# A change to a kernel

A Trainium2 kernel in raw Bass. Each change is traced through the code before it is run; then its result is given, and at the end why.

## The inputs

From the reference program:

~~~python
kernel_name = 'mk_perceiver_d1_seqx_r2_d7e19f'
~~~

The reference program's inputs, by name, type and shape:

~~~text
x: float32 [64, 32, 2048]
ctx_4096: float32 [64, 257, 2048]
L0_attn_Wq: float32 [2048, 64, 32]
L0_attn_bq: float32 [64, 32]
L0_attn_Wk: float32 [2048, 64, 1]
L0_attn_bk: float32 [64, 1]
L0_attn_Wv: float32 [2048, 64, 1]
L0_attn_bv: float32 [64, 1]
L0_ffn_weight_q3: int32 [131072, 32]
L0_ffn_weight_ranges: float16 [131072, 2]
L0_ffn_bias: float16 [2048]
~~~

## The kernel

This version passes the check below. Parts that the changes do not touch are left out, as marked.

~~~python
# ... lines 1 to 10 stand in the diff
P = 128
EPS = 1e-5
LO = 2048.0
def wait(eng, sem, value):
    if isinstance(value, int) and value <= 0:
# ... lines 16 to 19 left out
def at(eng, value):
    return value if isinstance(value, int) else eng.snap(value)
def late(i, turns):
    return not isinstance(i, int) or i >= turns
# ... lines 24 to 30 left out
def build(nc, x, ctx_kv, Wq, bq, Wk, bk, Wv, bv, q3, ranges, bias, out):
    B, Q, D = x.shape
    K = ctx_kv.shape[1]
    DH, H = Wq.shape[1], Wq.shape[2]
    NB = P // Q
    NT = B // NB
    DC = D // P
    KC = K // P
    DB = D // 512
    CPB = 512 // P
    NW = 3 * DH
    GROUP = q3.shape[1]
    G = D // GROUP
    assert K == KC * P + 1 and D == DH * H and NT % 2 == 0
    x_tok = x.rearrange("b q d -> (b q) d")
    out_tok = out.rearrange("b q d -> (b q) d")
    x2_dram = nc.dram_tensor("x2_scratch", (B * Q, D), F32).ap()
    with ExitStack() as ctx:
        def sb(name, shape, dt):
            return ctx.enter_context(nc.sbuf_tensor(name, shape, dt))
        def sem(name):
            return ctx.enter_context(nc.semaphore(name))
# ... lines 53 to 61 stand in the diff
    link(nc.gpsimd.tensor_tensor(v, stats[:, 1:2], eps, ALU.add))
    link(nc.gpsimd.tensor_tensor(y, v, minus_half, ALU.pow))
    link(nc.gpsimd.tensor_tensor(a, y, y, ALU.mult))
    link(nc.gpsimd.tensor_tensor(a, a, v, ALU.mult))
    link(nc.gpsimd.tensor_tensor(a, a, minus_half, ALU.mult))
    link(nc.gpsimd.tensor_tensor(a, a, three_halves, ALU.add))
    link(nc.gpsimd.tensor_tensor(r, y, a, ALU.mult))
    link(nc.gpsimd.tensor_tensor(a, stats[:, 0:1], r, ALU.mult))
    return nc.gpsimd.tensor_tensor(nb, a, minus_one, ALU.mult)
# ... lines 71 to 87 stand in the diff
            return ctx.enter_context(nc.sbuf_tensor(name, shape, dt))
        def psum(name, shape):
# ... lines 90 to 112 stand in the diff
        mv2 = sb("mv2", [P, 2])
        nf1 = sb("nf1", [P, 5])
        nf2 = sb("nf2", [P, 5])
        s_last = sb("s_last", [P, 2])
# ... lines 117 to 127 stand in the diff
        qkv_sums = psum("qkv_sums", [P, 512])
        x_loaded = [sem(f"x_loaded{n}") for n in range(2)]
        last_loaded = [sem(f"last_loaded{n}") for n in range(2)]
        keys_loaded = [sem(f"keys_loaded{n}") for n in range(DB + 1)]
        w_loaded = [sem(f"w_loaded{n}") for n in range(WRING)]
# ... lines 133 to 153 left out
        residual_ready = sem("residual_ready")
# ... lines 155 to 162 left out
        x2_stored = [sem(f"x2_stored{n}") for n in range(2)]
# ... lines 164 to 199 left out
        def _(sp):
            def load_x(i, p, freed=0):
                row0 = at(sp, i * P)
                wait(sp, residual_ready, freed)
                sp.dma_start(xa[:, p, :], x_tok[bass.ds(row0, P), :]).then_inc(x_loaded[p], 16)
            def load_last(i, p):
                batch = [at(sp, i * NB + b) for b in range(NB)]
                wait(sp, residual_ready, i - 1)
# ... lines 208 to 217 left out
            def load_first(i, p):
                batch = [at(sp, i * NB + b) for b in range(NB)]
                wait(sp, pv_filled, i * DB - DB)
                pass_by(sp, sp_passed)
                load_block(i, p, 0, batch)
            def load_others(i, p):
                batch = [at(sp, i * NB + b) for b in range(NB)]
                for n, d in enumerate(PV_ORDER[:-1]):
                    wait(sp, pv_filled, i * DB + (n + 1 - DB))
                    pass_by(sp, sp_passed)
                    load_block(i, p, d, batch)
            def store_x2(m, p):
                row0 = at(sp, m * P)
                wait(sp, x2_ready, m + 1)
                sp.dma_start(x2_dram[bass.ds(row0, P), :], xb[:, p, :]).then_inc(x2_stored[p], 16)
# ... lines 233 to 239 left out
            def tile(i, p):
                if late(i, 2):
                    store_x2(i - 2, p)
                if not isinstance(i, int) or i + 1 < NT:
                    load_others(i + 1, 1 - p)
                if not isinstance(i, int) or i + 2 < NT:
                    load_x(i + 2, p, freed=i + 1)
# ... lines 247 to 256 stand in the diff
                wait(pe, bank_emptied[s], n - 1)
                for j, block_in in enumerate(blocks):
                    mm = nc.tensor.transpose(bank[s][:, j * P:(j + 1) * P], block_in, ident[:])
                mm.then_inc(bank_full[s], 1)
# ... lines 261 to 263 left out
            def turn_chunk(i, p, c):
                block_slot = slot(c // CPB, p)
                if c % CPB == 0:
                    pe.wait_ge(keys_loaded[block_slot], keys_landed(i, p, c // CPB))
                for h in range(2):
                    turn(pair_use(i, c // 2), 2 * (c % 2) + h,
                         [keys[:, block_slot, 2 * h + b, kc, (c % CPB) * P:(c % CPB + 1) * P]
                          for b in range(2) for kc in range(KC)])
            def score_chunk(i, c):
# ... lines 273 to 278 left out
                for b in range(NB):
                    mm = nc.tensor.matmul(scores[b * Q:(b + 1) * Q, 0:K0], xn1T[:, c, b * Q:(b + 1) * Q],
                                          keysT[:, c % 4, b, :], start=(c == 0), stop=(c == DC - 1))
                mm.then_inc(chunk_scored, 1)
            def project(i):
# ... lines 284 to 286 left out
                for c in range(DC):
                    mm = nc.tensor.matmul(qkv_sums[:, 0:NW], xn2T[:, c, :], wqkv[:, c, :],
                                          start=(c == 0), stop=(c == DC - 1))
                mm.then_inc(qkv_done, 1)
# ... lines 291 to 297 left out
            def tile(i, p):
# ... lines 299 to 307 left out
                if isinstance(i, int) and i == 1:
                    pe.wait_ge(w_summed, DC)
# ... lines 310 to 314 left out
                for kc in range(KC):
                    mm = nc.tensor.transpose(scores[:, kc * P:(kc + 1) * P], probs[:, kc * P:(kc + 1) * P],
                                             ident[:])
                mm.then_inc(probsT_done, 1)
                pe.wait_ge(probsT_read, i + 1)
                for n, d in enumerate(PV_ORDER):
                    wait(pe, pv_emptied, i * DB + (n - 1))
                    for kc in range(KC):
                        for b in range(NB):
                            mm = nc.tensor.matmul(pvb[n % 2][b * Q:(b + 1) * Q, :],
# ... lines 325 to 327 left out
                    mm.then_inc(pv_filled, 1)
            pe.wait_ge(consts_ready, CONSTS_READY)
            turn_ahead(0, 0)
            tiles(pe, tile)
            pe.wait_ge(xn2_ready, NT)
# ... lines 333 to 335 left out
        def _(act):
# ... lines 337 to 342 left out
            def exp_slice(m, s):
                act.wait_ge(prod_ready, m * NS + (s + 1))
                nc.scalar.activation(prod[:, s], prod[:, s], ACT.Exp, scale=SCALE).then_inc(exp_ready, 1)
            def empty_chunk(i, c):
                wait(act, chunk_scored, i * DC + (c - 3))
# ... lines 348 to 350 left out
            def tile(i, p):
                for c in range(DC):
# ... lines 353 to 356 left out
                    if c in EXP_AFTER and late(i, 2):
                        exp_slice(i - 2, EXP_AFTER.index(c))
                act.wait_ge(negmax_ready, i + 1)
                wait(act, probsT_done, i)
                nc.scalar.activation(probs[:], scores[:, 0:K0], ACT.Exp, bias=row[:, 1:2],
                                     accum_out=row[:, 2:3]).then_inc(probs_ready, 1)
                nc.scalar.activation(row[:, 3:4], s_last[:, p:p + 1], ACT.Exp, bias=row[:, 1:2]).then_inc(probs_ready, 1)
                if not isinstance(i, int) or i + 1 < NT:
                    empty_tokens(xn1_use(i + 1), xn1T)
                act.wait_ge(probsT_done, i + 1)
                nc.scalar.copy(probsT[:].rearrange("p c n -> p (c n)"), scores[:, 0:K0]).then_inc(probsT_read, 1)
                if not isinstance(i, int) or i + 1 < NT:
                    empty_chunk(i + 1, 0)
                    empty_chunk(i + 1, 1)
            empty_tokens(xn1_use(0), xn1T)
# ... lines 372 to 381 stand in the diff
                dve.wait_ge(x_loaded[p], landed(i, p))
                wait(dve, factors1_ready, i)
                for d in range(DB):
                    nc.vector.bn_stats(bn1[:, d], xa[:, p, d * 512:(d + 1) * 512]).then_inc(bn1_step, 1)
                dve.wait_ge(bn1_step, (i + 1) * DB)
                pass_by(dve, dve_passed)
                nc.vector.bn_aggr(mv1[:], bn1[:].rearrange("p d s -> p (d s)")).then_inc(stats1_ready, 1)
            def normalise(i, factors_ready, xn_ready, target, source, factors):
                dve.wait_ge(factors_ready, i + 1)
                nc.vector.tensor_scalar(target, source, factors[:, 3:4], factors[:, 4:5], ALU.mult,
                                        ALU.add).then_inc(xn_ready, 1)
            def qkv_out(i, p):
                q, k = qkv[:, p, 0:DH], qkv[:, p, DH:2 * DH]
                dve.wait_ge(qkv_done, i)
                nc.vector.tensor_tensor(qkv[:, p], qkv_sums[:, 0:NW], bias_qkv[:], ALU.add).then_inc(qkv_read, 1)
                dve.wait_ge(qkv_read, i)
                nc.vector.tensor_reduce(kext[:, 0:1], k, AX.X, ALU.max).then_inc(ext_step, 1)
                nc.vector.tensor_reduce(kext[:, 1:2], k, AX.X, ALU.min).then_inc(ext_step, 1)
                dve.wait_ge(ext_step, i * 2)
                nc.vector.tensor_scalar(qlow[:], q, kext[:, 1:2], None, ALU.mult).then_inc(top_step, 1)
                dve.wait_ge(top_step, i)
                nc.vector.scalar_tensor_tensor(top[:, p], q, kext[:, 0:1], qlow[:],
                                               ALU.mult, ALU.max).then_inc(top_ready, 1)
            def sum_probs(m, s):
                dve.wait_ge(exp_ready, m * NS + (s + 1))
                nc.vector.tensor_reduce(den[:, s * DS:(s + 1) * DS], prod[:, s], AX.X,
                                        ALU.add).then_inc(den_ready, 1)
            def sum_weighted(m, s):
                dve.wait_ge(weighted_ready, m * NS + (s + 1))
                nc.vector.tensor_reduce(num[:, s * DS:(s + 1) * DS], prod[:, s], AX.X,
                                        ALU.add).then_inc(num_ready, 1)
            def finish_self(m):
                dve.wait_ge(den_ready, m * NS + NS)
                nc.vector.reciprocal(rden[:], den[:]).then_inc(rden_step, 1)
                dve.wait_ge(rden_step, m + 1)
                dve.wait_ge(num_ready, m * NS + NS)
                nc.vector.tensor_tensor(o[:], num[:], rden[:], ALU.mult).then_inc(o_ready, 1)
            def sum_heads(c):
                dve.wait_ge(w_loaded[c % WRING], 16 * (c // WRING + 1))
                nc.vector.tensor_reduce(wqkv[:, c, 0:DH],
                                        wstage[c % WRING].rearrange("p (d h) -> p d h", h=H),
                                        AX.X, ALU.add).then_inc(w_summed, 1)
            def score_last(i, p):
                dve.wait_ge(last_loaded[p], i * (8 * NB) + (16 - 8 * p) * NB)
# ... lines 426 to 429 left out
            def tile(i, p):
# ... lines 431 to 458 left out
                dve.wait_ge(chunk_scored, (i + 1) * DC)
# ... lines 460 to 462 left out
                nc.vector.tensor_scalar(row[:, 1:2], row[:, 0:1], s_last[:, p:p + 1], -1.0, ALU.max,
                                        ALU.mult).then_inc(negmax_ready, 1)
                dve.wait_ge(probs_ready, (i + 1) * 2)
                link(nc.vector.tensor_tensor(row[:, 4:5], row[:, 2:3], row[:, 3:4], ALU.add))
                link(nc.vector.reciprocal(row[:, 5:6], row[:, 4:5]))
                link(nc.vector.tensor_tensor(row[:, 6:7], row[:, 3:4], row[:, 5:6], ALU.mult))
                if late(i, 2):
                    dve.wait_ge(x2_stored[p], landed(i - 2, p))
                nc.vector.scalar_tensor_tensor(xb[:, p, :], last[:, p, :], row[:, 6:7], xa[:, p, :], ALU.mult,
                                               ALU.add).then_inc(residual_ready, 1)
                if isinstance(i, int) and i == 1:
                    qkv_out(i, 0)
                dve.wait_ge(residual_ready, i + 1)
                wait(dve, factors2_ready, i)
                for n, d in enumerate(PV_ORDER):
                    part = xb[:, p, d * 512:(d + 1) * 512]
                    dve.wait_ge(pv_filled, i * DB + (n + 1))
                    nc.vector.scalar_tensor_tensor(part, pvb[n % 2][:], row[:, 5:6], part, ALU.mult,
                                                   ALU.add).then_inc(pv_emptied, 1)
                    dve.wait_ge(pv_emptied, i * DB + (n + 1))
                    nc.vector.bn_stats(bn2[:, d], part).then_inc(bn2_step, 1)
# ... lines 484 to 489 stand in the diff
                    score_last(1, 1)
                dve.wait_ge(last_scored, i + 2 if more else NT)
                normalise(i, factors2_ready, xn2_ready, xn[:], xb[:, p, :], nf2)
            stats1(0, 0)
            normalise(0, factors1_ready, xn1_ready, xn[:], xa[:, 0, :], nf1)
            score_last(0, 0)
            dve.wait_ge(small_loaded, 48)
            nc.vector.tensor_reduce(bias_qkv[:, 0:DH], xb[:, 0, :].rearrange("p (d h) -> p d h", h=H), AX.X,
# ... lines 498 to 511 stand in the diff
                link = chain(pool, step, i * NORM_LINKS)
                pool.wait_ge(stats_ready, i + 1)
                wait(pool, xn_ready, i)
                norm_factors(nc, pool, link, mv, nf, consts).then_inc(factors_ready, 1)
            def product(m, p, s):
                n = m * NS + (s + 1)
                S = prod[:, s]
                nc.gpsimd.tensor_tensor(S, qkv[:, p, s * DS:(s + 1) * DS].unsqueeze(2).broadcast_to((P, DS, DH)),
                                        qkv[:, p, DH:2 * DH].unsqueeze(1).broadcast_to((P, DS, DH)),
                                        ALU.mult).then_inc(outer_step, 1)
                pool.wait_ge(outer_step, n)
                nc.gpsimd.tensor_tensor(S, S, top[:, p, s * DS:(s + 1) * DS].unsqueeze(2)
                                        .broadcast_to((P, DS, DH)), ALU.subtract).then_inc(prod_ready, 1)
            def weigh(m, p, s):
                pool.wait_ge(den_ready, m * NS + (s + 1))
                S = prod[:, s]
                nc.gpsimd.tensor_tensor(S, S, qkv[:, p, 2 * DH:3 * DH].unsqueeze(1).broadcast_to((P, DS, DH)),
                                        ALU.mult).then_inc(weighted_ready, 1)
            def products(m, p, slices):
                pool.wait_ge(top_ready, m + 1)
                for s in slices:
                    product(m, p, s)
            def add_self(m, p):
                pool.wait_ge(o_ready, m + 1)
                rows = xb[:, p, :].rearrange("p (d h) -> p d h", h=H)
                nc.gpsimd.tensor_tensor(rows, rows,
                                        o[:].unsqueeze(2).broadcast_to((P, DH, H)),
                                        ALU.add).then_inc(x2_ready, 1)
# ... lines 540 to 547 left out
            nc.gpsimd.memset(ident[:], 0.0).then_inc(consts_ready, 1)
            for n, value in enumerate(NORM_CONSTS):
                nc.gpsimd.memset(consts[:, n:n + 1], value).then_inc(consts_ready, 1)
            pool.wait_ge(consts_ready, CONSTS_READY - 1)
            nc.gpsimd.affine_select(out=ident[:], in_=ident[:], compare_op=ALU.not_equal, fill=1.0, base=0,
                                    pattern=[[-1, P]], channel_multiplier=1).then_inc(consts_ready, 1)
# ... lines 554 to 559 left out
            def load_w(c):
                wait(pool, w_summed, c - WRING + 1)
                pool.dma_start(wstage[c % WRING], Wq[c * P:(c + 1) * P].rearrange("p d h -> p (d h)")
                               ).then_inc(w_loaded[c % WRING], 16)
            factors(0, norm1_step, mv1, nf1, stats1_ready, factors1_ready, xn1_ready)
            factors(1, norm1_step, mv1, nf1, stats1_ready, factors1_ready, xn1_ready)
            pool.dma_start(wqkv[:, :, DH:2 * DH], Wk.rearrange("(c p) d o -> p c (d o)", p=P)
                           ).then_inc(wkv_loaded, 16)
            pool.dma_start(wqkv[:, :, 2 * DH:3 * DH], Wv.rearrange("(c p) d o -> p c (d o)", p=P)
# ... lines 569 to 573 left out
            for c in range(WRING, DC):
                load_w(c)
            products(0, 0, (0, 1))
            factors(1, norm2_step, mv2, nf2, stats2_ready, factors2_ready, xn2_ready)
            products(0, 0, (2, 3))
            with pool.Fori(1, NT // 2 - 1) as j:
                tile(j * 2, 0)
# ... lines 581 to 609 stand in the diff
        bn3 = sb("bn3", [P, DB, 6])
        mv3 = sb("mv3", [P, 2])
# ... lines 612 to 626 stand in the diff
        small_ready = sem("small_ready")
        bn3_step = sem("bn3_step")
        dve_passed3 = sem("dve_passed3")
        stats3_ready = sem("stats3_ready")
        norm3_step = sem("norm3_step")
# ... lines 632 to 637 stand in the diff
        def tiles(eng, tile):
            with eng.Fori(1, NT // 2 - 1) as j:
                tile(j * 2, 0)
                tile(j * 2 + 1, 1)
            tile(NT - 2, 0)
            tile(NT - 1, 1)
        def more(i):
            return not isinstance(i, int) or i + 1 < NT
        def landed(i, p):
            return i * 8 + (16 - 8 * p)
        def rows_use(t):
            return t + 1 if t < TPB else t + 3
        def token_use(i):
            return TPB + 1 + i if isinstance(i, int) and i < 2 else i + (OT + 1)
# ... lines 652 to 658 stand in the diff
                    sp.wait_ge(*freed)
                sp.dma_start(x2[:, p, :], x2_dram[bass.ds(row0, P), :]).then_inc(x2_loaded[p], 16)
            def store(i, p, count):
                row0 = at(sp, i * P)
# ... lines 663 to 682 stand in the diff
                store(i - 1, 1 - p, i * DB)
                if more(i):
                    load_x2(i + 1, 1 - p, freed=(out_stored[1 - p], landed(i - 1, 1 - p)))
            tiles(sp, tile)
            store(NT - 1, 1, NT * DB)
            for p in range(2):
                sp.wait_ge(out_stored[p], 16 * (NT // 2))
        @block.tensor
        def _(pe):
            def turn(n, s, blocks):
                wait(pe, turned_emptied[s], n - 1)
                for j, block_in in enumerate(blocks):
                    mm = nc.tensor.transpose(bank[s][:, j * P:(j + 1) * P], block_in, ident[:])
                mm.then_inc(turned_full[s], 1)
            def turn_tokens(i):
                pe.wait_ge(xn3_ready, i + 1)
# ... lines 699 to 716 stand in the diff
                turn_rows(t)
            turn_tokens(0)
            turn_tokens(1)
            for d in range(DB):
                for u in range(4):
                    pe.wait_ge(turned_emptied[u], rows_use(TPB * (d + 1) - 1))
                for p in range(2):
                    pe.wait_ge(small_ready, p + 1)
                    product(p, d, (2 * d + p) % DB, 2 * d + p)
                    if d + 1 < DB:
                        turn_rows(TPB * (d + 1) + 2 * p)
                        turn_rows(TPB * (d + 1) + 2 * p + 1)
            turn_tokens(2)
            def tile(i, p):
                pe.wait_ge(small_ready, i + 1)
                for d in range(DB):
                    if d == 2 and more(i):
                        turn_tokens(i + 1)
                    product(p, d, d, i * DB + d)
            tiles(pe, tile)
        @block.scalar
        def _(act):
            def token_high(i, p):
                for u in range(4):
                    act.wait_ge(turned_full[u], token_use(i))
# ... lines 742 to 750 stand in the diff
                rows_high(t)
            token_high(0, 0)
# ... lines 753 to 758 stand in the diff
                    token_high(i + 1, 1 - p)
            tiles(act, tile)
        @block.vector
        def _(dve):
            def stats(i, p):
                dve.wait_ge(x2_loaded[p], landed(i, p))
                wait(dve, factors3_ready, i)
                for d in range(DB):
                    nc.vector.bn_stats(bn3[:, d], x2[:, p, d * 512:(d + 1) * 512]).then_inc(bn3_step, 1)
                dve.wait_ge(bn3_step, (i + 1) * DB)
                pass_by(dve, dve_passed3)
                nc.vector.bn_aggr(mv3[:], bn3[:].rearrange("p d s -> p (d s)")).then_inc(stats3_ready, 1)
            def normalise(i, p):
                dve.wait_ge(factors3_ready, i + 1)
                if late(i, 1):
                    dve.wait_ge(turned_full[3], token_use(i - 1) if isinstance(i, int) else i + OT)
                nc.vector.tensor_scalar(xn3[:], x2[:, p, :], nf3[:, 3:4], nf3[:, 4:5], ALU.mult,
                                        ALU.add).then_inc(xn3_ready, 1)
            def token_low(i, p):
                for u in range(4):
                    dve.wait_ge(high_ready, 4 * (token_use(i) - 1) + u + 1 if isinstance(i, int)
                                else i * 4 + (4 * OT + u + 1))
                    part = slice(4 * u, 4 * u + 4)
                    nc.vector.tensor_tensor(x_low[:, p, part, :].rearrange("p c n -> p (c n)"), bank[u][:],
                                            x_high[:, p, part, :].rearrange("p c n -> p (c n)"),
# ... lines 784 to 815 stand in the diff
                    if t == 0:
                        normalise(0, 0)
# ... lines 818 to 820 left out
            for d in range(DB):
                for p in range(2):
# ... lines 823 to 830 stand in the diff
            stats(2, 0)
            normalise(2, 0)
            token_low(2, 0)
            def tile(i, p):
# ... lines 835 to 838 left out
                for d in range(DB):
                    if d == 2 and more(i):
                        token_low(i + 1, 1 - p)
                    add_residual(p, d, d, i * DB + (d + 1))
            tiles(dve, tile)
        @block.gpsimd
        def _(pool):
            def factors(i):
                link = chain(pool, norm3_step, i * NORM_LINKS)
                pool.wait_ge(stats3_ready, i + 1)
                wait(pool, xn3_ready, i)
                norm_factors(nc, pool, link, mv3, nf3, consts).then_inc(factors3_ready, 1)
# ... lines 851 to 874 stand in the diff
                if more(i):
                    factors(i + 1)
                    add_bias(i + 1, 1 - p)
# ... lines 878 to 880 left out
def kernel(**inputs):
    import numpy as np
    import concourse.bacc as bacc
    from concourse.bass_utils import run_bass_kernel_spmd
# ... lines 885 to 894 left out
~~~

## The check

Each version is built for the chip and then run in the instruction-level simulator with its race detector on. The run must end, and the outputs must be finite and agree with the reference within bounds. A version can fail by a data race, a semaphore race, a deadlock, NaN or inf, wrong values, a read of memory that it has not written, or a refusal by the build. The simulator fills memory that was never written with NaN and refuses most reads of bytes that still belong to an earlier tile. The race detector takes semaphore waits and drains, with what follows from them, as order. Queue order serves between TensorE's matmuls and transposes, except in the row-tile case below; on another engine it does not order a compute instruction's write after an earlier compute instruction's read, whatever the distance. It also counts as data races, when nothing orders them, two engines on one PSUM bank and 32-partition quadrant, reads included; two matmuls from different row tiles of one tiling mode into one bank and quadrant; and two Pool instructions in which different Q7 cores both read or both write the same 16 partitions, the cores being counted from each operand's start partition. A wait on an engine's compute instruction covers its earlier compute instructions. Most reads of SBUF or PSUM bytes last written under another tensor's name are refused, padding included.

## Change 1, to the kernel above

~~~diff
--- before.py
+++ after.py
@@ -1,10 +1,13 @@
 from contextlib import ExitStack
+from types import SimpleNamespace
 import concourse.bass as bass
 from concourse import mybir
 F32 = mybir.dt.float32
 F16 = mybir.dt.float16
 BF16 = mybir.dt.bfloat16
 I32 = mybir.dt.int32
+NS = 4
+LEVELS = 7.0
 ALU = mybir.AluOpType
 ACT = mybir.ActivationFunctionType
 AX = mybir.AxisListType
@@ -53,9 +56,52 @@
         ident = sb("ident", [P, P], F32)
         consts = sb("consts", [P, len(NORM_CONSTS)], F32)
         consts_ready = sem("consts_ready")
-        attention(nc, ident, consts, consts_ready, x_tok, ctx_kv, Wq, bq, Wk, bk, Wv, bv, x2_dram,
-                  NT, NB, Q, D, DC, KC, DB, CPB, DH, H, NW)
-        feed_forward(nc, ident, consts, x2_dram, q3, ranges, bias, out_tok, NT, D, DC, DB, CPB, GROUP, G)
+        OT = D // P
+        xa = sb("xa", [P, 2, D], F32)
+        last = sb("last", [P, 2, D], F32)
+        xb = sb("xb", [P, 2, D], F32)
+        prod = sb("prod", [P, 2 * D], F32)
+        xn1T = sb("xn1T", [P, DC, P], F32)
+        steps = xn1T[:].rearrange("p c n -> p (c n)")
+        shared = SimpleNamespace(
+            xa=xa, x2=xa,
+            last=last, w_nat=last,
+            xb=xb, w_low_last=xb[:].rearrange("p a d -> p (a d)").bitcast(F16)
+                               .rearrange("p (c n) -> p c n", n=512),
+            prod=prod[:].rearrange("p (s q k) -> p s q k", s=NS, k=DH),
+            w_high_last=prod[:].bitcast(F16).rearrange("p (c n) -> p c n", n=512),
+            xn1T=xn1T,
+            step_of=steps[:, 0:OT * G].rearrange("p (t g) -> p t g", g=G),
+            least_of=steps[:, OT * G:2 * OT * G].rearrange("p (t g) -> p t g", g=G),
+            rng=xa[:, 0, :].bitcast(F16)[:, 0:OT * G * 2].rearrange("p (t g r) -> p t g r", g=G, r=2),
+            qkv=sb("qkv", [P, 2, 3 * DH], F32),
+            top=sb("top", [P, 2, DH], F32),
+            den=sb("den", [P, DH], F32),
+            num=sb("num", [P, DH], F32),
+            rden=sb("rden", [P, DH], F32),
+            o=sb("o", [P, DH], F32),
+            q_rows=q3.rearrange("(t p g) r -> t p (g r)", p=P, g=G),
+            ranges=ranges.rearrange("(t p g) r -> p t g r", p=P, g=G),
+            rng_loaded=sem("rng_loaded"),
+            rows_loaded=[sem(f"rows_loaded{n}") for n in range(2)],
+            range_step=sem("range_step"),
+            ranges_ready=sem("ranges_ready"),
+            scaled=sem("scaled"),
+            w_ready=sem("w_ready"))
+        attention(nc, ident, consts, consts_ready, x_tok, ctx_kv, Wq, bq, Wk, bk, Wv, bv, x2_dram, shared,
+                  NT, NB, Q, D, DC, KC, DB, CPB, DH, H, NW, GROUP, G)
+        feed_forward(nc, ident, consts, x2_dram, bias, out_tok, shared, NT, D, DC, DB, CPB, DH, H, GROUP, G)
+def scale_rows(nc, dve, w, t, GROUP, G):
+    dve.wait_ge(w.rows_loaded[t % 2], 16 * (t // 2 + 1))
+    nc.vector.tensor_tensor(w.w_nat[:, t % 2, :].rearrange("p (g r) -> p g r", r=GROUP),
+                            w.w_nat[:, t % 2, :].bitcast(I32).rearrange("p (g r) -> p g r", r=GROUP),
+                            w.step_of[:, t, :].unsqueeze(2).broadcast_to((P, G, GROUP)),
+                            ALU.mult).then_inc(w.scaled, 1)
+def add_least(nc, pool, w, t, GROUP, G):
+    pool.wait_ge(w.scaled, t + 1)
+    rows = w.w_nat[:, t % 2, :].rearrange("p (g r) -> p g r", r=GROUP)
+    nc.gpsimd.tensor_tensor(rows, rows, w.least_of[:, t, :].unsqueeze(2).broadcast_to((P, G, GROUP)),
+                            ALU.add).then_inc(w.w_ready, 1)
 def norm_factors(nc, pool, link, stats, factors, consts):
     v, y, a, r, nb = (factors[:, n:n + 1] for n in range(5))
     minus_half, eps, three_halves, minus_one = (consts[:, n:n + 1] for n in range(4))
@@ -71,17 +117,16 @@
 NORM_LINKS = 8
 NORM_CONSTS = (-0.5, EPS, 1.5, -1.0)
 CONSTS_READY = 6
-def attention(nc, ident, consts, consts_ready, x_tok, ctx_kv, Wq, bq, Wk, bk, Wv, bv, x2_dram,
-              NT, NB, Q, D, DC, KC, DB, CPB, DH, H, NW):
+def attention(nc, ident, consts, consts_ready, x_tok, ctx_kv, Wq, bq, Wk, bk, Wv, bv, x2_dram, shared,
+              NT, NB, Q, D, DC, KC, DB, CPB, DH, H, NW, GROUP, G):
     SCALE = float(DH) ** -0.5
-    NS = 4
     DS = DH // NS
     K0 = KC * P
     WRING = 3
     XN2_PAIR = 4
     PROJECT_AT = 8
     PV_ORDER = tuple(range(1, DB)) + (0,)
-    EXP_AFTER = (2, 3, 4, 5)
+    EXP_AFTER = (1, 3, 5, 7)
     W_EARLY = 3
     with ExitStack() as ctx:
         def sb(name, shape, dt=F32):
@@ -90,23 +135,19 @@
             return ctx.enter_context(nc.psum_tensor(name, shape, F32))
         def sem(name):
             return ctx.enter_context(nc.semaphore(name))
+        xa, xb, xn1T, last, prod = shared.xa, shared.xb, shared.xn1T, shared.last, shared.prod
+        qkv, top, den, num, rden, o = shared.qkv, shared.top, shared.den, shared.num, shared.rden, shared.o
         keys = sb("keys", [P, DB + 1, NB, KC, 512])
-        last = sb("last", [P, 2, D])
-        xa = sb("xa", [P, 2, D])
-        xb = sb("xb", [P, 2, D])
         xn = sb("xn", [P, D])
-        xn1T = sb("xn1T", [P, DC, P])
         xn2T = sb("xn2T", [P, DC, P])
         keysT = sb("keysT", [P, 4, NB, K0])
         wqkv = sb("wqkv", [P, DC, NW])
         bias_qkv = sb("bias_qkv", [P, NW])
-        prod = sb("prod", [P, NS, DS, DH])
         wstage = [xb[:, 1, :]] + [prod[:, 2 * h:2 * h + 2].rearrange("p s q k -> p (s q k)")
                                          for h in range(2)]
         junk = sb("junk", [P, D], BF16)
         probs = sb("probs", [P, K0])
         probsT = sb("probsT", [P, KC, P])
-        qkv = sb("qkv", [P, 2, NW])
         bn1 = sb("bn1", [P, DB, 6])
         bn2 = sb("bn2", [P, DB, 6])
         mv1 = sb("mv1", [P, 2])
@@ -117,11 +158,6 @@
         row = sb("row", [P, 8])
         kext = sb("kext", [P, 2])
         qlow = sb("qlow", [P, DH])
-        top = sb("top", [P, 2, DH])
-        den = sb("den", [P, DH])
-        num = sb("num", [P, DH])
-        rden = sb("rden", [P, DH])
-        o = sb("o", [P, DH])
         bank = [psum(f"bank{n}", [P, 512]) for n in range(4)]
         scores = psum("scores", [P, 512])
         pvb = [psum(f"pv{n}", [P, 512]) for n in range(2)]
@@ -247,10 +283,13 @@
                     load_last(i + 2, p)
                     load_first(i + 2, p)
             tiles(sp, tile)
-            store_x2(NT - 2, 0)
-            store_x2(NT - 1, 1)
+            sp.wait_ge(residual_ready, NT - 1)
+            sp.dma_start(shared.rng, shared.ranges).then_inc(shared.rng_loaded, 16)
+            sp.dma_start(last[:, 0, :].bitcast(I32), shared.q_rows[0]).then_inc(shared.rows_loaded[0], 16)
+            sp.wait_ge(residual_ready, NT)
+            sp.dma_start(last[:, 1, :].bitcast(I32), shared.q_rows[1]).then_inc(shared.rows_loaded[1], 16)
             for p in range(2):
-                sp.wait_ge(x2_stored[p], 16 * (NT // 2))
+                sp.wait_ge(x2_stored[p], 16 * (NT // 2 - 1))
         @block.tensor
         def _(pe):
             def turn(n, s, blocks):
@@ -372,10 +411,9 @@
             empty_chunk(0, 0)
             empty_chunk(0, 1)
             tiles(act, tile)
+            for s in range(NS):
+                exp_slice(NT - 2, s)
             empty_tokens(xn2_use(NT), xn2T)
-            for m in (NT - 2, NT - 1):
-                for s in range(NS):
-                    exp_slice(m, s)
         @block.vector
         def _(dve):
             def stats1(i, p):
@@ -484,6 +522,15 @@
                 dve.wait_ge(bn2_step, (i + 1) * DB)
                 pass_by(dve, dve_passed)
                 nc.vector.bn_aggr(mv2[:], bn2[:].rearrange("p d s -> p (d s)")).then_inc(stats2_ready, 1)
+                if isinstance(i, int) and i == NT - 1:
+                    dve.wait_ge(shared.rng_loaded, 16)
+                    nc.vector.tensor_tensor(shared.step_of, shared.rng[:, :, :, 1], shared.rng[:, :, :, 0],
+                                            ALU.subtract).then_inc(shared.range_step, 1)
+                    nc.vector.tensor_scalar(shared.least_of, shared.rng[:, :, :, 0], LO, None,
+                                            ALU.mult).then_inc(shared.ranges_ready, 1)
+                    dve.wait_ge(shared.range_step, 1)
+                    nc.vector.tensor_scalar(shared.step_of, shared.step_of, LO / LEVELS, None,
+                                            ALU.mult).then_inc(shared.ranges_ready, 1)
                 if more:
                     dve.wait_ge(bank_full[3], xn1_use(i + 1))
                 if isinstance(i, int) and i == 0:
@@ -498,14 +545,15 @@
                                     ALU.add).then_inc(bias_step, 1)
             dve.wait_ge(bias_step, 1)
             tiles(dve, tile)
-            for m in (NT - 2, NT - 1):
-                for s in range(NS):
-                    sum_probs(m, s)
-                for s in range(NS):
-                    sum_weighted(m, s)
-                finish_self(m)
-                if m == NT - 2:
-                    qkv_out(NT, 1)
+            dve.wait_ge(shared.ranges_ready, 2)
+            scale_rows(nc, dve, shared, 0, GROUP, G)
+            for s in range(NS):
+                sum_probs(NT - 2, s)
+            scale_rows(nc, dve, shared, 1, GROUP, G)
+            for s in range(NS):
+                sum_weighted(NT - 2, s)
+            finish_self(NT - 2)
+            qkv_out(NT, 1)
         @block.gpsimd
         def _(pool):
             def factors(i, step, mv, nf, stats_ready, factors_ready, xn_ready):
@@ -581,29 +629,32 @@
                 tile(j * 2 + 1, 1)
             tile(NT - 2, 0)
             tile(NT - 1, 1)
-            for m, p in ((NT - 2, 0), (NT - 1, 1)):
-                if m == NT - 1:
-                    products(m, p, range(NS))
-                for s in range(NS):
-                    weigh(m, p, s)
-                add_self(m, p)
-def feed_forward(nc, ident, consts, x2_dram, q3, ranges, bias, out_tok, NT, D, DC, DB, CPB, GROUP, G):
-    LEVELS = 7.0
+            add_least(nc, pool, shared, 0, GROUP, G)
+            for s in range(NS):
+                weigh(NT - 2, 0, s)
+def feed_forward(nc, ident, consts, x2_dram, bias, out_tok, shared, NT, D, DC, DB, CPB, DH, H, GROUP, G):
+    SCALE = float(DH) ** -0.5
+    DS = DH // NS
+    SELF_ADDS = (5, 10)
+    SELF_PRODUCTS = (5, 6, 7, 8)
+    SELF_EXPS = (5, 6, 7, 8)
+    SELF_SUMS = {5: (0,), 6: (1,), 7: (2,), 8: (3,), 9: (4, 5, 6, 7)}
+    SELF_WEIGHS = {9: (0, 1, 2, 3)}
+    SELF_FINISH = 9
+    SELF_STORES = (7, 12)
     OT = D // P
     with ExitStack() as ctx:
         def sb(name, shape, dt=F32):
             return ctx.enter_context(nc.sbuf_tensor(name, shape, dt))
         def sem(name):
             return ctx.enter_context(nc.semaphore(name))
-        w_high = sb("w_high", [P, DC, D], F16)
-        w_low = sb("w_low", [P, DC, D], F16)
+        w_high = [sb(f"w_high{d}", [P, DC, 512], F16)[:] for d in range(DB - 1)] + [shared.w_high_last]
+        w_low = [sb(f"w_low{d}", [P, DC, 512], F16)[:] for d in range(DB - 1)] + [shared.w_low_last]
         bias_row = sb("bias_row", [P, D], F16)
-        w_nat = sb("w_nat", [P, 2, D])
-        x2 = sb("x2", [P, 2, D])
         xn3 = sb("xn3", [P, D])
-        rng = w_nat[:, 1, :].bitcast(F16)[:, 0:OT * G * 2].rearrange("p (t g r) -> p t g r", g=G, r=2)
-        step_of = sb("step_of", [P, OT, G])
-        least_of = sb("least_of", [P, OT, G])
+        w_nat, x2 = shared.w_nat, shared.x2
+        xb, qkv, top, prod = shared.xb, shared.qkv, shared.top, shared.prod
+        den, num, rden, o = shared.den, shared.num, shared.rden, shared.o
         x_high = sb("x_high", [P, 2, DC, P], F16)
         x_low = sb("x_low", [P, 2, DC, P], F16)
         x_small = sb("x_small", [P, 2, DC, P], F16)
@@ -612,15 +663,9 @@
         nf3 = sb("nf3", [P, 5])
         bank = [ctx.enter_context(nc.psum_tensor(f"turned{n}", [P, 512], F32)) for n in range(4)]
         y = [ctx.enter_context(nc.psum_tensor(f"y{n}", [P, 512], F32)) for n in range(DB)]
-        rng_loaded = sem("rng_loaded")
         bias_loaded = sem("bias_loaded")
-        w_loaded = [sem(f"rows_loaded{n}") for n in range(2)]
         x2_loaded = [sem(f"x2_loaded{n}") for n in range(2)]
         out_stored = [sem(f"out_stored{n}") for n in range(2)]
-        range_step = sem("range_step")
-        ranges_ready = sem("ranges_ready")
-        scaled = sem("scaled")
-        w_ready = sem("w_ready")
         turned_full = [sem(f"turned_full{n}") for n in range(4)]
         high_ready = sem("high_ready")
         turned_emptied = [sem(f"turned_emptied{n}") for n in range(4)]
@@ -632,6 +677,16 @@
         factors3_ready = sem("factors3_ready")
         xn3_ready = sem("xn3_ready")
         biased = sem("biased")
+        self_step = sem("self_step")
+        self_products = sem("self_products")
+        self_exps = sem("self_exps")
+        self_summed = sem("self_summed")
+        self_weighted = sem("self_weighted")
+        self_totals = sem("self_totals")
+        self_rden = sem("self_rden")
+        self_ready = sem("self_ready")
+        self_added = sem("self_added")
+        self_stored = sem("self_stored")
         y_filled = sem("y_filled")
         y_emptied = sem("y_emptied")
         TPB = CPB
@@ -652,7 +707,6 @@
         block = ctx.enter_context(nc.Block())
         @block.sync
         def _(sp):
-            q_rows = q3.rearrange("(t p g) r -> t p (g r)", p=P, g=G)
             def load_x2(i, p, freed=None):
                 row0 = at(sp, i * P)
                 if freed is not None:
@@ -663,20 +717,21 @@
                 sp.wait_ge(y_emptied, count)
                 sp.dma_start(out_tok[bass.ds(row0, P), :], x2[:, p, :]).then_inc(out_stored[p], 16)
             def load_rows(t):
-                if t == 1:
-                    sp.wait_ge(ranges_ready, 2)
-                elif t > 1:
-                    sp.wait_ge(turned_full[3], rows_use(t - 2))
-                sp.dma_start(w_nat[:, t % 2, :].bitcast(I32), q_rows[t]).then_inc(w_loaded[t % 2], 16)
-            sp.dma_start(rng.rearrange("p t g r -> p t (g r)"),
-                         ranges.rearrange("(t p g) r -> p t (g r)", p=P, g=G)).then_inc(rng_loaded, 16)
-            load_rows(0)
-            load_rows(1)
+                sp.wait_ge(turned_full[3], rows_use(t - 2))
+                sp.dma_start(w_nat[:, t % 2, :].bitcast(I32), shared.q_rows[t]
+                             ).then_inc(shared.rows_loaded[t % 2], 16)
+            def store_self(m, p):
+                sp.wait_ge(self_added, p + 1)
+                sp.dma_start(x2_dram[m * P:(m + 1) * P, :], xb[:, p, :]).then_inc(self_stored, 16)
             for p in range(2):
                 load_x2(p, p)
             sp.dma_start(bias_row[:], bias.unsqueeze(0).broadcast_to((P, D))).then_inc(bias_loaded, 16)
             for t in range(2, OT):
                 load_rows(t)
+                if t == SELF_STORES[0]:
+                    store_self(NT - 2, 0)
+                if t == SELF_STORES[1]:
+                    store_self(NT - 1, 1)
             store(0, 0, 2 * DB - 1)
             load_x2(2, 0, freed=(out_stored[0], 16))
             def tile(i, p):
@@ -699,18 +754,17 @@
                 for u in range(4):
                     turn(token_use(i), u, [xn3[:, (4 * u + j) * P:(4 * u + j + 1) * P] for j in range(4)])
             def turn_rows(t):
-                pe.wait_ge(w_ready, t + 1)
+                pe.wait_ge(shared.w_ready, t + 1)
                 for u in range(4):
                     turn(rows_use(t), u, [w_nat[:, t % 2, (4 * u + j) * P:(4 * u + j + 1) * P] for j in range(4)])
             def product(p, d, bank_of, filled):
                 wait(pe, y_emptied, filled - (DB - 1))
-                cols = slice(d * 512, (d + 1) * 512)
                 for c in range(DC):
-                    nc.tensor.matmul(y[bank_of][:], x_high[:, p, c, :], w_high[:, c, cols],
+                    nc.tensor.matmul(y[bank_of][:], x_high[:, p, c, :], w_high[d][:, c, :],
                                      start=(c == 0), stop=False)
-                    nc.tensor.matmul(y[bank_of][:], x_low[:, p, c, :], w_high[:, c, cols],
+                    nc.tensor.matmul(y[bank_of][:], x_low[:, p, c, :], w_high[d][:, c, :],
                                      start=False, stop=False)
-                    mm = nc.tensor.matmul(y[bank_of][:], x_small[:, p, c, :], w_low[:, c, cols],
+                    mm = nc.tensor.matmul(y[bank_of][:], x_small[:, p, c, :], w_low[d][:, c, :],
                                           start=False, stop=(c == DC - 1))
                 mm.then_inc(y_filled, 1)
             for t in range(TPB):
@@ -742,9 +796,11 @@
                     nc.scalar.copy(x_high[:, p, 4 * u:4 * u + 4, :].rearrange("p c n -> p (c n)"),
                                    bank[u][:]).then_inc(high_ready, 1)
             def rows_high(t):
+                if t == OT - TPB:
+                    act.wait_ge(self_totals, NS)
                 for u in range(4):
                     act.wait_ge(turned_full[u], rows_use(t))
-                    nc.scalar.activation(w_high[:, 4 * u:4 * u + 4, t * P:(t + 1) * P],
+                    nc.scalar.activation(w_high[t // TPB][:, 4 * u:4 * u + 4, (t % TPB) * P:(t % TPB + 1) * P],
                                          bank[u][:].rearrange("p (c n) -> p c n", n=P), ACT.Copy,
                                          scale=1.0 / LO).then_inc(high_ready, 1)
             for t in range(TPB):
@@ -753,6 +809,10 @@
             token_high(1, 1)
             for t in range(TPB, OT):
                 rows_high(t)
+                if t in SELF_EXPS:
+                    s = SELF_EXPS.index(t)
+                    act.wait_ge(self_products, s + 1)
+                    nc.scalar.activation(prod[:, s], prod[:, s], ACT.Exp, scale=SCALE).then_inc(self_exps, 1)
             token_high(2, 0)
             def tile(i, p):
                 if more(i):
@@ -784,32 +844,39 @@
                                             ALU.subtract).then_inc(turned_emptied[u], 1)
                 nc.vector.tensor_scalar(x_small[:, p], x_high[:, p], 1.0 / LO, None,
                                         ALU.mult).then_inc(small_ready, 1)
-            def scale_rows(t):
-                dve.wait_ge(w_loaded[t % 2], 16 * (t // 2 + 1))
-                nc.vector.tensor_tensor(w_nat[:, t % 2, :].rearrange("p (g r) -> p g r", r=GROUP),
-                                        w_nat[:, t % 2, :].bitcast(I32).rearrange("p (g r) -> p g r", r=GROUP),
-                                        step_of[:, t, :].unsqueeze(2).broadcast_to((P, G, GROUP)),
-                                        ALU.mult).then_inc(scaled, 1)
             def rows_low(t):
+                if t == OT - TPB:
+                    dve.wait_ge(self_stored, 32)
                 for u in range(4):
-                    part = (slice(None), slice(4 * u, 4 * u + 4), slice(t * P, (t + 1) * P))
+                    part = (slice(None), slice(4 * u, 4 * u + 4), slice((t % TPB) * P, (t % TPB + 1) * P))
                     dve.wait_ge(high_ready, 4 * (rows_use(t) - 1) + u + 1)
-                    nc.vector.scalar_tensor_tensor(w_low[part], w_high[part], -LO,
+                    nc.vector.scalar_tensor_tensor(w_low[t // TPB][part], w_high[t // TPB][part], -LO,
                                                    bank[u][:].rearrange("p (c n) -> p c n", n=P),
                                                    ALU.mult, ALU.add).then_inc(turned_emptied[u], 1)
             def add_residual(p, d, bank_of, filled):
                 dve.wait_ge(y_filled, filled)
                 part = x2[:, p, d * 512:(d + 1) * 512]
                 nc.vector.tensor_tensor(part, y[bank_of][:], part, ALU.add).then_inc(y_emptied, 1)
-            dve.wait_ge(rng_loaded, 16)
-            nc.vector.tensor_tensor(step_of[:], rng[:, :, :, 1], rng[:, :, :, 0], ALU.subtract).then_inc(range_step, 1)
-            nc.vector.tensor_scalar(least_of[:], rng[:, :, :, 0], LO, None, ALU.mult).then_inc(ranges_ready, 1)
-            dve.wait_ge(range_step, 1)
-            nc.vector.tensor_scalar(step_of[:], step_of[:], LO / LEVELS, None, ALU.mult).then_inc(ranges_ready, 1)
-            dve.wait_ge(ranges_ready, 2)
-            scale_rows(0)
+            def sum_self(s):
+                if s < NS:
+                    dve.wait_ge(self_exps, s + 1)
+                    nc.vector.tensor_reduce(den[:, s * DS:(s + 1) * DS], prod[:, s], AX.X,
+                                            ALU.add).then_inc(self_summed, 1)
+                else:
+                    s -= NS
+                    dve.wait_ge(self_weighted, s + 1)
+                    nc.vector.tensor_reduce(num[:, s * DS:(s + 1) * DS], prod[:, s], AX.X,
+                                            ALU.add).then_inc(self_totals, 1)
+            def finish_self():
+                dve.wait_ge(self_summed, NS)
+                nc.vector.reciprocal(rden[:], den[:]).then_inc(self_rden, 1)
+                dve.wait_ge(self_rden, 1)
+                dve.wait_ge(self_totals, NS)
+                dve.wait_ge(self_added, 1)
+                nc.vector.tensor_tensor(o[:], num[:], rden[:], ALU.mult).then_inc(self_ready, 1)
             for t in range(TPB):
-                scale_rows(t + 1)
+                if t > 0:
+                    scale_rows(nc, dve, shared, t + 1, GROUP, G)
                 rows_low(t)
                 if t < 2:
                     stats(t, t)
@@ -823,8 +890,12 @@
                     if d + 1 < DB:
                         for t in (TPB * (d + 1) + 2 * p, TPB * (d + 1) + 2 * p + 1):
                             if t + 1 < OT:
-                                scale_rows(t + 1)
+                                scale_rows(nc, dve, shared, t + 1, GROUP, G)
                             rows_low(t)
+                            for s in SELF_SUMS.get(t, ()):
+                                sum_self(s)
+                            if t == SELF_FINISH:
+                                finish_self()
                     if d == 0:
                         dve.wait_ge(biased, p + 1)
                     add_residual(p, d, (2 * d + p) % DB, 2 * d + p + 1)
@@ -851,24 +922,42 @@
             def add_bias(i, p):
                 pool.wait_ge(xn3_ready, i + 1)
                 nc.gpsimd.tensor_tensor(x2[:, p, :], x2[:, p, :], bias_row[:], ALU.add).then_inc(biased, 1)
-            def add_least(t):
-                pool.wait_ge(scaled, t + 1)
-                rows = w_nat[:, t % 2, :].rearrange("p (g r) -> p g r", r=GROUP)
-                nc.gpsimd.tensor_tensor(rows, rows, least_of[:, t, :].unsqueeze(2).broadcast_to((P, G, GROUP)),
-                                        ALU.add).then_inc(w_ready, 1)
-            pool.wait_ge(ranges_ready, 2)
-            add_least(0)
-            add_least(1)
+            def add_self(p):
+                rows = xb[:, p, :].rearrange("p (d h) -> p d h", h=H)
+                nc.gpsimd.tensor_tensor(rows, rows, o[:].unsqueeze(2).broadcast_to((P, DH, H)),
+                                        ALU.add).then_inc(self_added, 1)
+            def product(s):
+                S = prod[:, s]
+                nc.gpsimd.tensor_tensor(S, qkv[:, 1, s * DS:(s + 1) * DS].unsqueeze(2).broadcast_to((P, DS, DH)),
+                                        qkv[:, 1, DH:2 * DH].unsqueeze(1).broadcast_to((P, DS, DH)),
+                                        ALU.mult).then_inc(self_step, 1)
+                pool.wait_ge(self_step, s + 1)
+                nc.gpsimd.tensor_tensor(S, S, top[:, 1, s * DS:(s + 1) * DS].unsqueeze(2)
+                                        .broadcast_to((P, DS, DH)), ALU.subtract).then_inc(self_products, 1)
+            def weigh(s):
+                pool.wait_ge(self_summed, s + 1)
+                S = prod[:, s]
+                nc.gpsimd.tensor_tensor(S, S, qkv[:, 1, 2 * DH:3 * DH].unsqueeze(1).broadcast_to((P, DS, DH)),
+                                        ALU.mult).then_inc(self_weighted, 1)
+            add_least(nc, pool, shared, 1, GROUP, G)
             factors(0)
-            add_least(2)
-            add_least(3)
+            add_least(nc, pool, shared, 2, GROUP, G)
             factors(1)
-            add_least(4)
-            pool.wait_ge(bias_loaded, 16)
-            add_bias(0, 0)
-            add_bias(1, 1)
-            for t in range(TPB + 1, OT):
-                add_least(t)
+            for t in range(3, OT):
+                add_least(nc, pool, shared, t, GROUP, G)
+                if t == 4:
+                    pool.wait_ge(bias_loaded, 16)
+                    add_bias(0, 0)
+                    add_bias(1, 1)
+                if t == SELF_ADDS[0]:
+                    add_self(0)
+                if t in SELF_PRODUCTS:
+                    product(SELF_PRODUCTS.index(t))
+                for s in SELF_WEIGHS.get(t, ()):
+                    weigh(s)
+                if t == SELF_ADDS[1]:
+                    pool.wait_ge(self_ready, 1)
+                    add_self(1)
             factors(2)
             add_bias(2, 0)
             def tile(i, p):
~~~

### Trace

1. Hunks in order.
- Imports: `NS = 4` and `LEVELS` become globals.
- `build`: xa, last, xb, prod, xn1T, qkv, top, den, num, rden, o become outer tensors, with aliases for w_nat, x2, rng, step_of, least_of, w_high_last, w_low_last. Seven kinds of shared semaphore appear, plus `scale_rows` and `add_least`.
- Attention: signature, buffers, `EXP_AFTER = (1, 3, 5, 7)`.
- SP tail: two x2 stores replaced by rng and row loads.
- ACT tail: only slices of NT-2, placed earlier.
- DVE: step_of/least_of in tile NT-1; the tail gets `scale_rows` 0 and 1 and drops tile NT-1's sums.
- Pool tail: `add_least` 0 and weighing of NT-2.
- feed_forward: weights split by d, `self_*` semaphores, tile NT-1's self attention and both residual adds interleaved, late stores, Pool order changed.

2. Shapes. `4 * u + j` over 16 chunks gives D = 2048, so DB = 4, OT = 16, TPB = 4. Half of prod holds one 2048-wide wstage, so DH*DH = 4096 and DH = 64, H = 32. step_of and least_of need 32*G of xn1T's 2048 elements, which holds for G up to 64; GROUP is 32, so G is 64.

3. Does SBUF hold feed_forward? Outer: 4*16384 + 8192 = 73728; qkv 1536, top 512, four of 256 = 3072; ident 512, consts 16: 77328. Inner: six weight pieces of 16384 = 98304, bias_row 4096, xn3 8192, three x_ tensors of 8192 = 24576: 135168; bn3 96, mv3 8, nf3 20. Total 212620. Padding the small ones to 32 bytes adds 52: 212672. The Trainium skill's SBUF page gives 224 minus 16 KiB, about 208 KiB = 212992. It fits, with very little to spare. Attention, with NB = 4 and KC = 2, comes to about 211770 and is essentially unchanged. PSUM is 4 + 4 banks.

4. SP tail. rng lands in xa[:, 0]. Tile NT-2 uses slot 0, and its last reader is the residual, which increments `residual_ready` to NT-1; SP waits for exactly that. last[:, 0] has the same last reader. last[:, 1] waits for NT. In-loop stores cover m = 0..NT-3, which is NT/2 - 1 per slot, matching `16 * (NT // 2 - 1)`. The rng DMA keeps g and r as separate dims; they are contiguous on both sides, so the same bytes are named.

5. Can the new DVE wait on `rng_loaded` lock? SP must first store NT-3, but DVE already waited `x2_stored[p]` for i-2 before the residual of NT-1. No cycle.

6. step_of overwrites xn1T. The PE reads it for scoring; DVE passed `chunk_scored, (i + 1) * DC` earlier in that tile, and ACT refills xn1T only for i + 1 < NT. The in-place scaling waits `range_step, 1`, and the readers wait `ranges_ready, 2`. Pool reads least_of after `scaled`, which follows those waits.

7. `EXP_AFTER` goes from (2, 3, 4, 5) to (1, 3, 5, 7). ACT waits only for `prod_ready` of tile i-2. The start code finishes products(0, 0) before tile 2, so Pool is a tile ahead. Some of the ACT and DVE tile lines are left out; nothing printed makes chunks up to 7 depend on those sums.

8. Attention's tail. ACT's exp of NT-2 precedes `empty_tokens(xn2_use(NT))`; it needs Pool's products of NT-2, issued in Pool's tile part, not the final projection. Pool: add_least(0) needs scaled 1, given by DVE before the sums; weigh then needs den_ready. DVE's scale_rows(1) needs rows_loaded[1], issued after residual NT. finish_self overwrites o, read by add_self(NT-3): weighted_ready of NT-2 covers that earlier Pool instruction. qkv_out(NT, 1) fills slot 1, whose old Pool readers are covered by the same waits.

9. feed_forward start. The block boundary separates rng's reads from load_x2 into xa. SP load_rows(2) waits turned_full[3] >= 1, from PE after w_ready 1. Pool now runs 1, factors0, 2, factors1, 3. factors(1) needs stats3_ready 2, after rows_low(1), which needs w_ready 2; and xn3_ready 1, from `normalise(0, 0)` at t == 0, which needs factors(0). rows_low(3) needs add_least(3), whose predecessors are all met by t = 1. Closed.

10. Self products, t = 5..8. Pool product(0) follows add_least(5), which needs scaled 6; DVE gave that before rows_low(4). ACT exp waits self_products 1; DVE sum waits self_exps 1 after rows_low(5). At t = 9: add_least(9) comes first, so PE turns row 9; weighs wait self_summed 1..4 from t = 5..8; DVE sums 4..7 wait self_weighted 1..4. finish_self then waits self_added 1, given at Pool t = 5, before overwriting o. Pool at t = 10 needs scaled 11, issued before rows_low(9), then self_ready 1. No cycle.

11. Stores. SP after load_rows(7) needs self_added 1; after load_rows(12) it needs self_added 2, from Pool t = 10. DVE scale_rows(13) waits for load_rows(13), issued after that store and turned_full of row 11; rows_low(11) comes earlier on DVE. Then DVE waits self_stored 32. Both DMAs share one semaphore, but only the full total is awaited, so the partial-count warning does not apply.

12. Does w_high_last overwrite live prod? rows_high(12) waits `self_totals, NS`; that covers DVE reads, Pool weighs through self_weighted, and ACT's own exps through self_exps and self_summed. w_low_last over xb waits both stores, which follow the Pool adds. Product d = 3 waits turned_emptied for row 15, after all 512 columns are written, under the same tensor names.

13. x2_dram rows NT-2 and NT-1. The first later load, load_x2(2, 0), follows y_emptied 7, which is d = 3, p = 0, after DVE's self_stored 32 wait. Even NT = 4 is ordered.

14. Operands. Pool touches only SBUF; ACT and DVE outputs of the new work are SBUF; Pool operands all start at partition 0. Arithmetic matches the removed code: subtract top, exp with SCALE, sum, weigh by v, multiply by rden, add.

15. Weighing: no fault was found. The riskiest new access is rows_high(12) writing over prod, closed by `act.wait_ge(self_totals, NS)`; xb is closed by `dve.wait_ge(self_stored, 32)`. Residual doubts are the thin SBUF margin and the unprinted tile lines. The version is expected to pass.

Verdict before the run: it passes the check (chance of passing: 85 in 100).

### Result

The version passed the check.

## Why change 1 passed

A near version deadlocked:

~~~text
DeadlockException: Deadlock detected!
simulate(): machine quiescent with 51 timeline(s) still parked — deadlock:
  core 0 I-4775: parked on SemWait { wait: SyncWait { sync_type: semaphore, id: 178, ant_name: Some("turned_full3"), wait_mode: sem_ge_imm, wait_value: Some(16), wait_reg: None }, receive_overhead_ns: 0 }
  core 0 I-5424: parked on SemWait { wait: SyncWait { sync_type: semaphore, id: 180, ant_name: Some("turned_emptied0"), wait_mode: sem_ge_imm, wait_value: Some(15), wait_reg: None }, receive_overhead_ns: 29 }
~~~

From that version to this one:

~~~diff
--- before.py
+++ after.py
@@ -642,4 +642,5 @@
     SELF_WEIGHS = {9: (0, 1, 2, 3)}
     SELF_FINISH = 9
+    SELF_STORES = (7, 12)
     OT = D // P
     with ExitStack() as ctx:
@@ -728,7 +729,8 @@
             for t in range(2, OT):
                 load_rows(t)
-                if t == SELF_ADDS[0]:
+                if t == SELF_STORES[0]:
                     store_self(NT - 2, 0)
-            store_self(NT - 1, 1)
+                if t == SELF_STORES[1]:
+                    store_self(NT - 1, 1)
             store(0, 0, 2 * DB - 1)
             load_x2(2, 0, freed=(out_stored[0], 16))
~~~

The riskiest point is a wait cycle over `self_stored`. On `t == OT - TPB`, which is row 12, DVE holds `rows_low(12)` at `dve.wait_ge(self_stored, 32)`, because `w_low_last` lies over `xb`. Both x2 stores must therefore be issued by SP before any SP wait that needs row 12 emptied.

SP's `load_rows(t)` waits `turned_full[3]` for `rows_use(t - 2)`. Row 13 is the first that needs row 12 emptied, so `load_rows(15)`, which waits for 16, is the first such wait.

The near version put `store_self(NT - 1, 1)` after the whole loop. Its message fits exactly. `turned_full3` >= 16 is SP at `load_rows(15)`, and `turned_emptied0` >= 15 is PE turning row 13, waiting for row 12. By the printed code, DVE waits at `self_stored` 32 for the second store, which stands behind SP's load; the two parks shown do not include DVE's.

Here `SELF_STORES = (7, 12)` issues it after `load_rows(12)`, which waits only for row 10 (value 13). The store's own `self_added` 2 comes from Pool at `t == SELF_ADDS[1]`, after row 10, and needs only `self_ready` from row 9. Nothing in that chain needs row 12. The rule, an in-order queue with a blocking wait ahead of the instruction that would release it, comes from the code and the message. Moving the first store from 5 to 7 is not needed to break this cycle.

The trace in hindsight. The forecast was right. Step 11 decided it, with step 10 supplying `self_ready` and `self_added`: it placed the second store after `load_rows(12)` and before DVE's wait for `self_stored` 32. It did not state the limit, that the store must precede `load_rows(15)`.

Step 1 is false in "Seven kinds of shared semaphore": there are six names, and `rows_loaded` being a pair makes seven semaphores. The other numbers recount correctly, including 212672 bytes against about 208 KiB.

The pass settles the thin SBUF margin for this build. Steps 7 and 8 rested partly on left-out tile lines, and the pass settles them for the simulator. The chip is not run.

To carry over. When stores that release a reused buffer are interleaved with ring loads on one queue, find the first load whose wait depends on the consumer blocked on those stores, and check that every store is issued before it.
